# Per-edge score lookup in the edge phase: wide one-pass matmuls over two PSUM banks, with the three bf16 parts summed on the Vector engine

A Trainium2 kernel in raw Bass, reviewed for correctness before it was run.

## The reference

~~~python
import numpy as np
import jax
import jax.numpy as jnp
def _softmax(x, axis=-1):
    return jax.nn.softmax(x, axis=axis)
def _gelu(x):
    return jax.nn.gelu(x, approximate=True)
def _silu(x):
    return jax.nn.silu(x)
def _sigmoid(x):
    return jax.nn.sigmoid(x)
def _layernorm(x, axis=-1, eps=1e-05):
    m = jnp.mean(x, axis=axis, keepdims=True)
    v = jnp.var(x, axis=axis, keepdims=True)
    return (x - m) / jnp.sqrt(v + eps)
def _scatter_add(tgt, idx, src, axis=0):
    return tgt.at[idx].add(src)
def _segment_sum(src, seg, n):
    return jax.ops.segment_sum(src, seg, n)
kernel_name = 'mk_gnn_ffn_d1_gnn_r16_d39c63'
def setup_inputs(seed: int=0):
    np.random.seed(seed)
    _w = jnp.asarray
    def _rec_inputs():
        import jax
        import jax.numpy as jnp
        _gk = jax.random.key(seed)
        x = -0.000202 + 1 * jax.random.normal(jax.random.fold_in(_gk, 1), (6250, 256), jnp.float32)
        src = jax.random.randint(jax.random.fold_in(_gk, 2), (100000,), 0, 6250, jnp.int32)
        dst = jnp.minimum((6250 * jax.random.uniform(jax.random.fold_in(_gk, 3), (100000,)) ** 2.0).astype(jnp.int32), 99999)
        _o = jnp.argsort(dst, stable=True)
        src = src[_o]
        dst = dst[_o]
        return (x, src, dst)
    x, src, dst = _rec_inputs()
    def _L0_gnn_setup():
        import jax, jax.numpy as jnp
        import numpy as np
        N_NODES = 25000
        N_EDGES = 25000
        D_IN = 256
        D_OUT = 256
        HEADS = 8
        HEAD_DIM = D_OUT // HEADS
        NEG_SLOPE = 0.2
        LN_EPS = 1e-05
        def layer_norm(x, g, b):
            mu = jnp.mean(x, axis=-1, keepdims=True)
            var = jnp.mean((x - mu) ** 2, axis=-1, keepdims=True)
            return (x - mu) * jax.lax.rsqrt(var + LN_EPS) * g + b
        def gelu_tanh(x):
            c = np.sqrt(2.0 / np.pi).astype(np.float32)
            return 0.5 * x * (1.0 + jnp.tanh(c * (x + 0.044715 * x ** 3)))
        key = jax.random.key(seed)
        ks = jax.random.split(key, 16)
        s_in = 1.0 / np.sqrt(D_IN)
        s_out = 1.0 / np.sqrt(D_OUT)
        s_ff = 1.0 / np.sqrt(4 * D_OUT)
        return {'x': jax.random.normal(ks[0], (N_NODES, D_IN), jnp.float32), 'edge_index': jax.random.randint(ks[1], (2, N_EDGES), 0, N_NODES, jnp.int64), 'W': jax.random.normal(ks[2], (D_IN, HEADS * HEAD_DIM), jnp.float32) * s_in, 'att_src': jax.random.normal(ks[3], (HEADS, HEAD_DIM), jnp.float32) * s_out, 'att_dst': jax.random.normal(ks[4], (HEADS, HEAD_DIM), jnp.float32) * s_out, 'bias': jnp.zeros((D_OUT,), jnp.float32), 'W_res': jax.random.normal(ks[5], (D_IN, D_OUT), jnp.float32) * s_in, 'ln1_g': jnp.ones((D_IN,), jnp.float32), 'ln1_b': jnp.zeros((D_IN,), jnp.float32), 'ln2_g': jnp.ones((D_OUT,), jnp.float32), 'ln2_b': jnp.zeros((D_OUT,), jnp.float32), 'ffn_w1': jax.random.normal(ks[6], (D_OUT, 4 * D_OUT), jnp.float32) * s_out, 'ffn_b1': jnp.zeros((4 * D_OUT,), jnp.float32), 'ffn_w2': jax.random.normal(ks[7], (4 * D_OUT, D_OUT), jnp.float32) * s_ff, 'ffn_b2': jnp.zeros((D_OUT,), jnp.float32)}
    _L0_gnn_all = _L0_gnn_setup()
    _L0_gnn_in = {k: v for k, v in _L0_gnn_all.items() if k in ('W', 'att_src', 'att_dst', 'bias', 'W_res', 'ln1_g', 'ln1_b', 'ln2_g', 'ln2_b', 'ffn_w1', 'ffn_b1', 'ffn_w2', 'ffn_b2')}
    del _L0_gnn_all
    def _L0_ffn_setup():
        import jax, jax.numpy as jnp
        import numpy as np
        TOP_K = 2
        LN_EPS = 1e-05
        key = jax.random.key(seed)
        ks = jax.random.split(key, 8)
        B, S, D, E, H = (16, 1024, 256, 8, 1024)
        x = jax.random.normal(ks[0], (B, S, D), dtype=jnp.float32)
        Wr = jax.random.normal(ks[1], (D, E), dtype=jnp.float32) * 0.1
        br = jnp.zeros((E,), dtype=jnp.float32)
        ln_g = jnp.ones((E, D), dtype=jnp.float32)
        ln_b = jnp.zeros((E, D), dtype=jnp.float32)
        W1 = jax.random.normal(ks[2], (E, D, H), dtype=jnp.float32) * (1.0 / np.sqrt(D))
        b1 = jnp.zeros((E, H), dtype=jnp.float32)
        W2 = jax.random.normal(ks[3], (E, H, D), dtype=jnp.float32) * (1.0 / np.sqrt(H))
        b2 = jnp.zeros((E, D), dtype=jnp.float32)
        return {'x': x, 'Wr': Wr, 'br': br, 'ln_g': ln_g, 'ln_b': ln_b, 'W1': W1, 'b1': b1, 'W2': W2, 'b2': b2}
    _L0_ffn_all = _L0_ffn_setup()
    _L0_ffn_in = {k: v for k, v in _L0_ffn_all.items() if k in ('Wr', 'br', 'ln_g', 'ln_b', 'W1', 'b1', 'W2', 'b2')}
    del _L0_ffn_all
    return {'x': x, 'src': src, 'dst': dst, 'L0_gnn_W': _L0_gnn_in['W'], 'L0_gnn_att_src': _L0_gnn_in['att_src'], 'L0_gnn_att_dst': _L0_gnn_in['att_dst'], 'L0_gnn_bias': _L0_gnn_in['bias'], 'L0_gnn_W_res': _L0_gnn_in['W_res'], 'L0_gnn_ln1_g': _L0_gnn_in['ln1_g'], 'L0_gnn_ln1_b': _L0_gnn_in['ln1_b'], 'L0_gnn_ln2_g': _L0_gnn_in['ln2_g'], 'L0_gnn_ln2_b': _L0_gnn_in['ln2_b'], 'L0_gnn_ffn_w1': _L0_gnn_in['ffn_w1'], 'L0_gnn_ffn_b1': _L0_gnn_in['ffn_b1'], 'L0_gnn_ffn_w2': _L0_gnn_in['ffn_w2'], 'L0_gnn_ffn_b2': _L0_gnn_in['ffn_b2'], 'L0_ffn_Wr': _L0_ffn_in['Wr'], 'L0_ffn_br': _L0_ffn_in['br'], 'L0_ffn_ln_g': _L0_ffn_in['ln_g'], 'L0_ffn_ln_b': _L0_ffn_in['ln_b'], 'L0_ffn_W1': _L0_ffn_in['W1'], 'L0_ffn_b1': _L0_ffn_in['b1'], 'L0_ffn_W2': _L0_ffn_in['W2'], 'L0_ffn_b2': _L0_ffn_in['b2']}
def reference(x, src, dst, L0_gnn_W, L0_gnn_att_src, L0_gnn_att_dst, L0_gnn_bias, L0_gnn_W_res, L0_gnn_ln1_g, L0_gnn_ln1_b, L0_gnn_ln2_g, L0_gnn_ln2_b, L0_gnn_ffn_w1, L0_gnn_ffn_b1, L0_gnn_ffn_w2, L0_gnn_ffn_b2, L0_ffn_Wr, L0_ffn_br, L0_ffn_ln_g, L0_ffn_ln_b, L0_ffn_W1, L0_ffn_b1, L0_ffn_W2, L0_ffn_b2):
    import jax
    import jax.numpy as jnp
    def _L0_gnn_ref(x, edge_index, W, att_src, att_dst, bias, W_res, ln1_g, ln1_b, ln2_g, ln2_b, ffn_w1, ffn_b1, ffn_w2, ffn_b2):
        import jax, jax.numpy as jnp
        import numpy as np
        N_NODES = 25000
        N_EDGES = 25000
        D_IN = 256
        D_OUT = 256
        HEADS = 8
        HEAD_DIM = D_OUT // HEADS
        NEG_SLOPE = 0.2
        LN_EPS = 1e-05
        def layer_norm(x, g, b):
            mu = jnp.mean(x, axis=-1, keepdims=True)
            var = jnp.mean((x - mu) ** 2, axis=-1, keepdims=True)
            return (x - mu) * jax.lax.rsqrt(var + LN_EPS) * g + b
        def gelu_tanh(x):
            c = np.sqrt(2.0 / np.pi).astype(np.float32)
            return 0.5 * x * (1.0 + jnp.tanh(c * (x + 0.044715 * x ** 3)))
        N = x.shape[0]
        xn = layer_norm(x, ln1_g, ln1_b)
        loops = jnp.arange(N, dtype=edge_index.dtype)
        src = jnp.concatenate([edge_index[0], loops])
        dst = jnp.concatenate([edge_index[1], loops])
        h = (xn @ W).reshape(N, HEADS, HEAD_DIM)
        a_src = jnp.einsum('nhd,hd->nh', h, att_src)
        a_dst = jnp.einsum('nhd,hd->nh', h, att_dst)
        e = jax.nn.leaky_relu(a_src[src] + a_dst[dst], NEG_SLOPE)
        emax = jax.ops.segment_max(e, dst, num_segments=N)
        ee = jnp.exp(e - emax[dst])
        denom = jax.ops.segment_sum(ee, dst, num_segments=N)
        alpha = ee / denom[dst]
        msg = h[src] * alpha[:, :, None]
        agg = jax.ops.segment_sum(msg, dst, num_segments=N)
        out = agg.reshape(N, HEADS * HEAD_DIM) + xn @ W_res + bias
        out = layer_norm(out, ln2_g, ln2_b)
        ff = gelu_tanh(out @ ffn_w1 + ffn_b1) @ ffn_w2 + ffn_b2
        return out + ff
    def _L0_ffn_ref(x, Wr, br, ln_g, ln_b, W1, b1, W2, b2):
        import jax, jax.numpy as jnp
        import numpy as np
        TOP_K = 2
        LN_EPS = 1e-05
        B, S, D = x.shape
        N = B * S
        xt = x.reshape(N, D)
        logits = xt @ Wr + br
        probs = jax.nn.softmax(logits, axis=-1)
        top_p, top_idx = jax.lax.top_k(probs, TOP_K)
        weights = top_p / top_p.sum(axis=-1, keepdims=True)
        mu = xt.mean(axis=-1, keepdims=True)
        var = ((xt - mu) ** 2).mean(axis=-1, keepdims=True)
        xn = (xt - mu) * jax.lax.rsqrt(var + LN_EPS)
        xe = xn[None, :, :] * ln_g[:, None, :] + ln_b[:, None, :]
        h = jax.nn.gelu(jnp.einsum('end,edh->enh', xe, W1) + b1[:, None, :], approximate=False)
        y = jnp.einsum('enh,ehd->end', h, W2) + b2[:, None, :]
        y_tok = jnp.transpose(y, (1, 0, 2))
        sel = jnp.take_along_axis(y_tok, top_idx[:, :, None], axis=1)
        out = (weights[:, :, None] * sel).sum(axis=1)
        return out.reshape(B, S, D)
    edge_index = jnp.stack([src, dst])
    x = x + _L0_gnn_ref(_layernorm(x, axis=-1), edge_index, L0_gnn_W, L0_gnn_att_src, L0_gnn_att_dst, L0_gnn_bias, L0_gnn_W_res, L0_gnn_ln1_g, L0_gnn_ln1_b, L0_gnn_ln2_g, L0_gnn_ln2_b, L0_gnn_ffn_w1, L0_gnn_ffn_b1, L0_gnn_ffn_w2, L0_gnn_ffn_b2)
    x = x + _L0_ffn_ref(_layernorm(x, axis=-1)[None], L0_ffn_Wr, L0_ffn_br, L0_ffn_ln_g, L0_ffn_ln_b, L0_ffn_W1, L0_ffn_b1, L0_ffn_W2, L0_ffn_b2)[0]
    return x
_drawn_inputs = setup_inputs
def setup_inputs(seed=0):
    import zlib
    import numpy as np
    out = dict(_drawn_inputs(seed))
    spreads = {'L0_gnn_bias': (0.0, 0.1),
     'L0_gnn_ln1_g': (1.0, 0.2),
     'L0_gnn_ln1_b': (0.0, 0.1),
     'L0_gnn_ln2_g': (1.0, 0.2),
     'L0_gnn_ln2_b': (0.0, 0.1),
     'L0_gnn_ffn_b1': (0.0, 0.1),
     'L0_gnn_ffn_b2': (0.0, 0.1),
     'L0_ffn_br': (0.0, 0.1),
     'L0_ffn_ln_g': (1.0, 0.2),
     'L0_ffn_ln_b': (0.0, 0.1),
     'L0_ffn_b1': (0.0, 0.1),
     'L0_ffn_b2': (0.0, 0.1)}
    factors = {}
    for name, (base, spread) in spreads.items():
        noise = np.random.default_rng([zlib.crc32(name.encode()), seed]).standard_normal(out[name].shape)
        drawn = base * np.exp(spread * noise) if base else spread * noise
        out[name] = jnp.asarray(drawn.astype(out[name].dtype))
    for name, factor in factors.items():
        out[name] = (out[name] * factor).astype(out[name].dtype)
    return out
~~~

## The kernel before

This version passed the check below.

Parts that the change does not touch are left out, as marked.

~~~python
from contextlib import ExitStack
import concourse.bass as bass
from concourse import mybir
F32 = mybir.dt.float32
I32 = mybir.dt.int32
BF16 = mybir.dt.bfloat16
U32 = mybir.dt.uint32
F32R = mybir.dt.float32r
ALU = mybir.AluOpType
ACT = mybir.ActivationFunctionType
AX = mybir.AxisListType
P = 128
BIG = 1.0e30
EPS = 1e-5
SLOPE = 0.2
def build(nc, x, src, dst, gW, att_src, att_dst, g_bias, gW_res, ln1_g, ln1_b, ln2_g, ln2_b,
          f_w1, f_b1, f_w2, f_b2, Wr, br, ln_g, ln_b, W1, b1, W2, b2, out):
    N, D = x.shape
    HEADS, HD = att_src.shape
    HID = f_w1.shape[1]
    E = Wr.shape[1]
    KC = D // P
    MC = HID // P
    NT = -(-N // P)
    NB = -(-NT // 4)
    EB = 256
    NEB = dst.shape[0] // EB
    WIN = NT + 1
    GS = 8
    NG = -(-(NEB + NT - 1) // GS)
    NSTEP = NG * GS
    NK = -(-NSTEP // P)
    GT = 2 * GS
    HC = HD + 1
    AGG = HEADS * HC
    ROW = AGG + HEADS
    WROW = ROW + HEADS
    last_rows = N - (NT - 1) * P
    SLOT = 2 * P
    NS = (2 * N + E * (SLOT - 1)) // SLOT
    CAP = -(-N // SLOT) * SLOT + SLOT
    XROW = D + 1 + E
    SQ = 32
    assert SLOT // SQ * KC * SQ == 2 * D
    NGB = 4
    ctx = ExitStack()
    with ctx:
        pe, dve, act, pool, sp = nc.tensor, nc.vector, nc.scalar, nc.gpsimd, nc.sync
        def sem(name):
            return ctx.enter_context(nc.semaphore(name))
        def dram(name, shape, dt=F32):
            return nc.dram_tensor(name, shape, dt, kind="Internal").ap()
# ... lines 53 to 61 left out
        def rows_of(b):
            return slice(4 * b * P, (4 * b + tiles_of(b)) * P)
        node_table = dram("node_table", [NT * P, ROW])
        residual = dram("residual", [NT * P, D])
        turned = dram("turned", [NT, P, D])
# ... lines 67 to 70 left out
        WSZ = KC * HID
        PIECE = 512
        NPIECE = 2 * WSZ // PIECE
        split_w = dram("split_w", [E + 1, 2, P, 2 * WSZ])
        bank = [ctx.enter_context(nc.psum_tensor(f"bank{i}", [P, 512], F32)) for i in range(8)]
        def keep(name, shape, dt=F32):
            return ctx.enter_context(nc.sbuf_tensor(name, shape, dt))
# ... lines 78 to 97 left out
        def sb1(name, shape, dt=F32):
            return early.enter_context(nc.sbuf_tensor(name, shape, dt))
        OH0 = NGB * GT * ROW
        OT0 = OH0 + 2 * GT * P
        edge_mem = sb1("edge_mem", [P, OT0 + 2 * GT * P])
        def part(offset, *shape):
            return cut(edge_mem, offset, *shape)
        def half_part(offset):
            return part(offset, GT * P // 2).bitcast(BF16).rearrange("p (t n) -> p t n", n=P)
        gath = [part(i * GT * ROW, GT, ROW) for i in range(NGB)]
        onehot = [part(OH0 + i * GT * P, GT, P) for i in range(2)]
        onehot16 = [half_part(OT0 + i * GT * P // 2) for i in range(2)]
        onehot_t = [half_part(OT0 + (2 + i) * GT * P // 2) for i in range(2)]
        o = 2 * GT * ROW
        xs = [part(o + i * 4 * D, 4, D) for i in range(3)]
        o += 12 * D
# ... lines 114 to 139 left out
        rows_d = part(PB0 + 1600 + 2 * NK * EB, NK, EB + 2)
        rows_n = part(PB0 + 1600 + 3 * NK * EB + 16, NK, EB)
        rows_p = part(PB0 + 1600 + 4 * NK * EB + 16, NK * EB // 2).bitcast(BF16).rearrange("p (c e) -> p c e", e=EB)
        assert PB0 + 1600 + 4 * NK * EB + 16 + NK * EB // 2 <= OT0 + 2 * GT * P - P
        src_f = rows_i[:, :, :].bitcast(F32)
        count = sb1("count", [P, 4 * 5])
        kf, tf, wf = count[:, 0:NK], count[:, NK:2 * NK], count[:, 2 * NK:3 * NK]
        kcol = sb1("kcol", [P, NK], I32)
        iota_col = sb1("iota_col", [P, 1])
        tk_i = sb1("tk_i", [P, NK], I32)
        iota_i = part(OT0 + 2 * GT * P - P, P).bitcast(I32)
        seg_new = [sb1(f"seg_new{i}", [HEADS * GS, EB]) for i in range(2)]
        seg_last = [sb1(f"seg_last{i}", [HEADS * GS, EB]) for i in range(2)]
        seg_max = sb1("seg_max", [HEADS * GS, EB])
        asrc = sb1("asrc", [P, 2, GS, HEADS])
        cand = sb1("cand", [P, 2, GS, 3, HEADS + 1], BF16)
        cand_rest = sb1("cand_rest", [P, 2, GS, HEADS])
        old = sb1("old", [P, GS, 2 * HEADS])
        newm = sb1("newm", [P, GS, HEADS])
        nodeval = sb1("nodeval", [P, GS, 2 * HEADS])
        parts = sb1("parts", [P, GS, 3, 2 * HEADS], BF16)
        rest = sb1("rest", [P, GS, 2 * HEADS])
        shift0 = sb1("shift0", [P, GS, HEADS])
        absent = sb1("absent", [P, GS])
        whole = sb1("whole", [P, GS, HEADS + 1])
        exponent = sb1("exponent", [P, GT + GS, HEADS])
        score, scale_arg = exponent[:, 0:GT, :], exponent[:, GT:GT + GS, :]
        piece_full = [sb1(f"piece_full{i}", [P, PIECE]) for i in range(2)]
        piece_hi, piece_lo = ([sb1(f"piece_{n}{i}", [P, PIECE], F32R) for i in range(2)] for n in ("hi", "lo"))
        early.close()
        SBUF_END = 229344
        table_at = [SBUF_END]
        def sb4(name, shape, dt=F32):
            size = 4
            for d in shape[1:]:
                size *= d
            table_at[0] -= -(-size // 32) * 32
            return nc.alloc_sbuf_tensor_at(name, shape, dt, offset=table_at[0])
        per_exp = sb4("per_exp", [P, 4, E])
        slot_e = sb4("slot_e", [1, NS, E])
        slot_f = sb4("slot_f", [1, 5, NS])
        slot_i = sb4("slot_i", [1, 3, NS], I32)
        fill_at = sb4("fill_at", [1, E], I32)
        filling = sb4("filling", [P, 2, XROW])
        middle = ExitStack()
        def sb2(name, shape, dt=F32):
            return middle.enter_context(nc.sbuf_tensor(name, shape, dt))
        BUF = GT * ROW
        layer_w2 = sb2("layer_w2", [P, BUF], F32R)
# ... lines 189 to 193 left out
        fw2 = cut(layer_w2, 0, MC, 2, D)
        res_in, x_in = [[cut(layer_in, (8 * s_ + 4 * i) * D, 4, D) for i in range(2)] for s_ in range(2)]
        g2_row = cut(layer_in, 16 * D, D)
        hid_hi = cut(layer_hid, 0, MC, 512)
        layer_rounded = sb2("layer_rounded", [P, MC * 512 + 4 * KC * 512], F32R)
        hid_lo = cut(layer_rounded, 0, MC, 512)
        o = MC * 512
        out_hi, out_lo = [[cut(layer_rounded, o + (2 * s_ + i) * KC * 512, KC, 512) for s_ in range(2)] for i in range(2)]
        o += 4 * KC * 512
        layer_mem = sb2("layer_mem", [P, 16 * D + 4 * D + 2 * KC * 512 + 4 * 512 + 2 * D])
# ... lines 204 to 226 left out
        def sb3(name, shape, dt=F32):
            return late.enter_context(nc.sbuf_tensor(name, shape, dt))
        NTB = 6
        WEIGHTS = 4 * BUF
# ... lines 231 to 235 left out
        o = WEIGHTS
        ehid_hi, ehid_lo = [[cut(eround, o + (2 * s_ + i) * MC * SLOT, MC, SLOT) for i in range(2)] for s_ in range(2)]
        o += 4 * MC * SLOT
        xin_hi, xin_lo = [[cut(eround, o + (2 * s_ + i) * KC * SLOT, KC, SLOT) for i in range(2)] for s_ in range(2)]
        b2_b = cut(win_mem, 0, E, D)
        expert_mem = sb3("expert_mem", [P, 6 * XROW + 6 * D + 4 * SLOT + 2 * KC * SLOT])
# ... lines 242 to 260 left out
        stats_ready, root_ready, normed = sem("stats_ready"), sem("root_ready"), sem("normed")
        x_turned, xnT_ready = sem("x_turned"), sem("xnT_ready")
        h_made, h_kept, table_written = sem("h_made"), sem("h_kept"), sem("table_written")
        turned_stored = [sem(f"turned_stored{i}") for i in range(2)]
        res_consts, res_made, res_kept = sem("res_consts"), sem("res_made"), sem("res_kept")
        xn_loaded, residual_written = [[sem(f"{n}{i}") for i in range(2)] for n in ("xn_loaded", "residual_written")]
        prep_loaded, steps_located, win_spread = sem("prep_loaded"), sem("steps_located"), sem("win_spread")
        firsts_ready, firsts_spread = sem("firsts_ready"), sem("firsts_spread")
        rows_gathered, new_ready, last_ready = sem("rows_gathered"), sem("new_ready"), sem("last_ready")
        steps_stored, places_made, place_rows_stored = sem("steps_stored"), sem("places_made"), sem("place_rows_stored")
        cols_turned, cols_copied, src_as_float = sem("cols_turned"), sem("cols_copied"), sem("src_as_float")
        gathered = [sem(f"gathered{i}") for i in range(NGB)]
        seg_loaded = [sem(f"seg_loaded{i}") for i in range(2)]
        oh_ready, oht_ready, oh_wide = sem("oh_ready"), sem("oht_ready"), sem("oh_wide")
        oht_step = sem("oht_step")
        places_loaded = [sem(f"places_loaded{i}") for i in range(2)]
        asrc_ready, asrc_turned = sem("asrc_ready"), sem("asrc_turned")
        scanned, masked = sem("scanned"), sem("masked")
        cand_turned, cand_high, cand_left, cand_middle, cand_split = (
            sem(n) for n in ("cand_turned", "cand_high", "cand_left", "cand_middle", "cand_split"))
        maxima_made, maxima_read = sem("maxima_made"), sem("maxima_read")
        scale_taken, parts_ready = sem("scale_taken"), sem("parts_ready")
        edge_vals, scored, weights_ready, weighted = sem("edge_vals"), sem("scored"), sem("weights_ready"), sem("weighted")
        summed, added = sem("summed"), sem("added")
        edge_setup = sem("edge_setup")
        piece_loaded, piece_stored = ([sem(f"{n}{i}") for i in range(2)] for n in ("piece_loaded", "piece_stored"))
        piece_high, piece_low = sem("piece_high"), sem("piece_low")
        n_const = KC + 4
        def nodes_sp():
            load_x(0)
            for k in range(KC):
                sp.dma_start(Wc[:, k, 0:D], gW[k * P:(k + 1) * P, :]).then_inc(const_loaded, 16)
            for s, vec in enumerate((att_src, att_dst)):
                sp.dma_start(att[:, s, :], vec.rearrange("h d -> (h d)").unsqueeze(0).to_broadcast([P, D])).then_inc(const_loaded, 16)
            prep_sp(0)
            with nc.allow_non_contiguous_dma(reason="a few small vectors, one element per partition"):
                sp.dma_start(g1[:, 0, :], ln1_g.rearrange("(k p) -> p k", p=P)).then_inc(const_loaded, 16)
                sp.dma_start(g1[:, 1, :], ln1_b.rearrange("(k p) -> p k", p=P)).then_inc(const_loaded, 16)
            load_x(1)
            load_x(2)
            for i in range(1, NB + 2):
                if i == NB - 2:
                    load_x(NB - 1)
                if i <= NB:
                    store_turned(i - 1)
                if i + 2 < NB - 1:
                    load_x(i + 2)
                if i >= 2:
                    store_table(i - 2)
# ... lines 310 to 316 left out
        def store_table(b):
# ... lines 318 to 320 left out
            sp.dma_start(node_table[rows_of(b), :].rearrange("(t p) c -> p t c", p=P),
                         win[:, 4 * b:4 * b + n, 0:ROW]).then_inc(table_written, 16)
        def turned_all(eng):
            eng.wait_ge(turned_stored[0], 16 * KC * ((NB + 1) // 2))
# ... lines 325 to 343 left out
        def stats_of(srcs, which):
            stats, mv, _ = norm_bufs[which]
            n = len(srcs)
            for j, xt in enumerate(srcs):
                t = step(dve.bn_stats(stats[:, j, :], xt))
            dve.wait_ge(dve_step, t)
# ... lines 350 to 353 left out
        def normalize(j, to, xt, which):
            _, mv, rstd = norm_bufs[which]
            return dve.tensor_scalar(to, xt, mv[:, j, 0:1], rstd[:, j:j + 1], ALU.subtract, ALU.mult)
        def inverse_root(n, which):
            _, mv, rstd = norm_bufs[which]
            return pool.tensor_tensor(rstd[:, 0:n], mv[:, 0:n, 1], neg_half[:, 0:n], ALU.pow)
        def nodes_dve():
# ... lines 361 to 364 left out
            dve.tensor_copy(ident16[:, :], ident[:, :]).then_inc(dve_const, 1)
            dve.memset(win[:, :, 0:AGG].rearrange("p w (h c) -> p w h c", c=HC)[:, :, :, HD:HC], 1.0).then_inc(win_set, 1)
            dve.wait_ge(win_set, 1)
            dve.memset(win[:, NT, :], 0.0).then_inc(win_set, 1)
# ... lines 369 to 382 left out
        def attention_columns():
            dve.wait_ge(const_loaded, 16 * n_const)
            for k in range(KC):
                for s in range(2):
# ... lines 387 to 389 left out
                    ins = dve.tensor_reduce(Wc[:, k, D + s * HEADS:D + (s + 1) * HEADS],
                                            att_tmp.rearrange("p (h d) -> p h d", d=HD), AX.X, ALU.add)
                    if last:
                        ins.then_inc(win_set, 1)
# ... lines 394 to 459 left out
        def nodes_act():
            for i in range(NB + 2):
# ... lines 462 to 472 left out
                if i >= 2:
                    b = i - 2
                    act.wait_ge(win_set, 2)
                    for j in range(tiles_of(b)):
                        w = 4 * b + j
                        act.wait_ge(h_made, w + 1)
                        act.copy(win[:, w, 0:AGG].rearrange("p (h c) -> p h c", c=HC)[:, :, 0:HD],
                                 bank[2 + w % 3][:, 0:D].rearrange("p (h d) -> p h d", d=HD))
                        act.copy(win[:, w, AGG:WROW], bank[2 + w % 3][:, D:D + 2 * HEADS]).then_inc(h_kept, 1)
        dst_rows = dst.rearrange("(b e) -> b e", e=EB)
        src_rows = src.rearrange("(b e) -> b e", e=EB)
        COLS = (7, 8, 10)
        GATHER_AT = (3, 4)
        assert NK * P <= 512
        COUNT_AT = (2, 3)
# ... lines 488 to 499 left out
        def prep_pool(i):
# ... lines 501 to 504 left out
            if i in GATHER_AT:
                pool.wait_ge(steps_located, 1)
                half = -(-NK // 2)
                for c in (range(half), range(half, NK))[GATHER_AT.index(i)]:
                    at = bass.IndirectOffsetOnAxis(ap=tk_i[:, c:c + 1], axis=0)
                    pool.indirect_dma_start(rows_i[:, c, :], None, dst_rows, at).then_inc(rows_gathered, 16)
                    pool.indirect_dma_start(rows_s[:, c, :].bitcast(I32), None, src_rows, at).then_inc(rows_gathered, 16)
        def prep_pe(i):
            if i == 0:
                pe.wait_ge(firsts_ready, 1)
                pe.wait_ge(pool_const, 7)
                pe.matmul(bank[7][:, 0:NEB], ones[0:1, :], first_w[0:1, :], start=True, stop=True).then_inc(firsts_spread, 1)
            if i == 4:
                pe.wait_ge(steps_located, 2)
                for c in range(NK):
                    ins = pe.matmul(bank[7][0:1, c * P:(c + 1) * P], wf[:, c:c + 1], ident[:, :], start=True, stop=True)
                ins.then_inc(win_spread, 1)
            if i in COLS:
# ... lines 523 to 535 left out
        def prep_dve(i):
# ... lines 537 to 546 left out
            if i in COUNT_AT:
                if i == COUNT_AT[0]:
# ... lines 549 to 551 left out
                    dve.wait_ge(firsts_spread, 1)
                half = -(-NK // 2)
                for c in (range(half), range(half, NK))[COUNT_AT.index(i)]:
                    t = step(dve.tensor_scalar(le, bank[7][:, 0:NEB], kf[:, c:c + 1], None, ALU.is_le))
                    dve.wait_ge(dve_step, t)
                    t = step(dve.tensor_reduce(tf[:, c:c + 1], le, AX.X, ALU.add))
                    dve.wait_ge(dve_step, t)
            if i == COUNT_AT[1]:
                t = step(dve.tensor_scalar(tf, tf, -1.0, None, ALU.add))
                dve.wait_ge(dve_step, t)
                dve.tensor_copy(tk_i[:, :], tf).then_inc(steps_located, 1)
                t = step(dve.tensor_tensor(wf, kf, tf, ALU.subtract))
                dve.wait_ge(dve_step, t)
                dve.tensor_scalar(kf, wf, float(P), None, ALU.mult).then_inc(steps_located, 1)
                dve.wait_ge(steps_located, 2)
            if i == 9:
# ... lines 568 to 571 left out
                dve.wait_ge(dve_step, t)
                t = step(dve.tensor_tensor(win_delta[:, :, :], wr, wr[:, :, 0:1].to_broadcast([1, NG, GS]), ALU.subtract))
                dve.wait_ge(dve_step, t)
                t = step(dve.tensor_tensor(win_delta[:, :, :], win_delta[:, :, :], win_shift[:, :, :], ALU.logical_shift_left))
                dve.wait_ge(dve_step, t)
                for half in (GS // 2, GS // 4, GS // 8):
                    t = step(dve.tensor_tensor(win_delta[:, :, 0:half], win_delta[:, :, 0:half], win_delta[:, :, half:2 * half], ALU.bitwise_or))
                    dve.wait_ge(dve_step, t)
                step(dve.tensor_tensor(win_word[:, :], wr[:, :, 0], win_delta[:, :, 0], ALU.bitwise_or))
            if i == 6:
                dve.wait_ge(rows_gathered, 16 * 2 * NK)
                t = step(dve.memset(rows_d[:, :, :], -1.0e6))
                dve.wait_ge(dve_step, t)
                for c in range(NK):
                    t = step(dve.tensor_scalar(rows_d[:, c, 1:EB + 1], rows_i[:, c, :], kf[:, c:c + 1], None, ALU.subtract))
                dve.wait_ge(dve_step, t)
                dve.tensor_copy(src_f, rows_s.bitcast(I32)).then_inc(src_as_float, 1)
                dve.tensor_copy(rows_p, rows_d[:, :, 1:EB + 1]).then_inc(places_made, 1)
                for c in range(NK):
                    t = step(dve.tensor_tensor(rows_n[:, c, :], rows_d[:, c, 1:EB + 1], rows_d[:, c, 0:EB], ALU.not_equal))
                dve.wait_ge(dve_step, t)
                dve.tensor_scalar(rows_n, rows_n, -BIG, None, ALU.mult).then_inc(new_ready, 1)
            if i in COLS:
                target = (src_col, dst_col, last_col)[COLS.index(i)]
                for j in range(2):
                    dve.wait_ge(cols_turned, 2 * COLS.index(i) + j + 1)
                    dve.tensor_copy(target[:, :, j], bank[5 + j][:, 0:NK * P]).then_inc(cols_copied, 1)
            if i == 9:
                dve.wait_ge(steps_stored, 16)
                for c in range(NK):
                    ins = dve.tensor_tensor(rows_n[:, c, :], rows_d[:, c, 1:EB + 1], rows_d[:, c, 2:EB + 2], ALU.not_equal)
                ins.then_inc(last_ready, 1)
        b_asrc, b_cand = bank[0], bank[0]
        b_edge = bank[1][:, 0:GT * 2 * HEADS].rearrange("p (t c) -> p t c", c=2 * HEADS)
        b_ms = bank[7][:, 0:GS * 3 * (HEADS + 1)].rearrange("p (k i c) -> p k i c", i=3, c=HEADS + 1)
        b_exp = bank[2][:, 0:(GT + GS) * HEADS].rearrange("p (t h) -> p t h", h=HEADS)
        wgt, scale = b_exp[:, 0:GT, :], b_exp[:, GT:GT + GS, :]
        b_res = bank[3][:, 0:D]
        assert NT < NG
        n_small = 1 + KC + 3 + 3 * E
        n_table = 16 * NB
        QUART = GT // 4
        LATE = [(3 * QUART + k, 3 * QUART + k + 1) for k in range(QUART)]
        PIECES_M = [(0, QUART), (QUART, 2 * QUART), (2 * QUART, 3 * QUART)] + LATE
        NM = len(PIECES_M)
        def piece_of(t):
            return next(m for m, (a, z) in enumerate(PIECES_M) if a <= t < z)
        W_pieces = [[w[e].rearrange("(k p) c -> p k c", p=P) for e in range(E)] + [f.rearrange("(k p) c -> p k c", p=P)]
                    for w, f in ((W1, f_w1), (W2, f_w2))]
        N_PIECES = (E + 1) * NPIECE
        def pieces_of(g):
            return range(N_PIECES * g // (NG - 2), N_PIECES * (g + 1) // (NG - 2)) if 0 <= g < NG - 2 else range(0)
        def piece_at(i):
            e, q = (i // NPIECE + E) % (E + 1), i % NPIECE
            return e, q // (NPIECE // 2), q % (NPIECE // 2)
        def load_piece(i):
            e, which, q = piece_at(i)
            columns = (HID, D)[which]
# ... lines 630 to 663 left out
        def edges_pool():
            pool.wait_ge(table_written, n_table)
            pool.wait_ge(cols_copied, 2 * 3)
            for g in range(NG):
                if g == 2:
                    turned_all(pool)
                for t in range(GT):
                    if g >= 2 and t % QUART == 0:
                        if t == QUART:
# ... lines 673 to 734 left out
        def residual_product(w):
# ... lines 736 to 740 left out
            for k in range(KC):
                pe.matmul(b_res, xn_in[w % 2][:, k * P:(k + 1) * P], Wres[:, k, :], start=(k == 0), stop=False)
            pe.matmul(b_res, ones[0:1, :], bias_row[0:1, :], start=False, stop=True).then_inc(res_made, 1)
        def keep_residual(w):
            act.wait_ge(res_made, w + 1)
# ... lines 746 to 748 left out
        def edges_act():
# ... lines 750 to 753 left out
            for g in range(-1, NG + 1):
                n = g + 1
                if n < NG:
                    gb = gath[n % NGB].rearrange("p (k j) c -> p k j c", j=2)
                    act.wait_ge(gathered[n % NGB], 16 * GT * (n // NGB + 1))
                    if n >= 1:
                        act.wait_ge(asrc_turned, n)
                    act.copy(asrc[:, :, :, :], gb[:, :, :, AGG:ROW].rearrange("p k j h -> p j k h")).then_inc(asrc_ready, 1)
                    o16 = onehot16[n % 2]
                    if n >= 2:
                        act.wait_ge(maxima_made, n - 1)
                        act.wait_ge(oh_wide, n - 1)
                    for t in range(GT):
                        k = n * GS + t // 2
                        ins = act.activation(o16[:, t, :], iota16[:, :], ACT.Abs, scale=-1.0, bias=dst_col[:, k, t % 2:t % 2 + 1])
                    ins.then_inc(act_step, 1)
                    act.wait_ge(act_step, n + 1)
                    act.activation(o16, o16, ACT.Relu, scale=-1.0, bias=ones[:, 0:1]).then_inc(oh_ready, 1)
                    oht = onehot_t[n % 2].rearrange("p t n -> p (t n)")
                    act.wait_ge(places_loaded[n % 2], 16 * (n // 2 + 1))
                    act.activation(oht, oht, ACT.Abs, scale=-1.0, bias=iota_col[:, 0:1]).then_inc(oht_step, 1)
# ... lines 775 to 788 left out
                if 0 <= g < NG:
                    act.wait_ge(scale_taken, g + 1)
                    act.wait_ge(scored, g + 1)
                    if g >= 1:
                        act.wait_ge(weighted, NM * g)
# ... lines 794 to 803 left out
        def edges_pe():
            pe.wait_ge(edge_setup, 1)
            pe.wait_ge(cols_copied, 2 * 3)
            pe.wait_ge(h_kept, NT)
            pe.wait_ge(xnT_ready, KC * NB)
            pe.wait_ge(dve_const, 3)
            for g in range(-1, NG + 1):
                n = g + 1
                if g >= 1:
                    for k in range(GS):
                        sum_step(g - 1, k)
                        if k == 1 and g - 1 < NT:
                            residual_product(g - 1)
                if n < NG:
                    pe.wait_ge(asrc_ready, n + 1)
                    if n >= 1:
                        pe.wait_ge(cand_left, n)
                    for j in range(2):
                        ins = pe.transpose(b_asrc[0:HEADS * GS, j * P:(j + 1) * P], asrc[:, j, :, :].rearrange("p k h -> p (k h)"), ident[:, :])
                    ins.then_inc(asrc_turned, 1)
                if 0 <= g < NG:
                    pe.wait_ge(parts_ready, g + 1)
                    pe.wait_ge(oht_ready, g + 1)
                    if g >= 1:
                        pe.wait_ge(scored, g)
                    for t in range(GT):
                        for i in range(3):
                            ins = pe.matmul(b_edge[:, t, :], onehot_t[g % 2][:, t, :], parts[:, t // 2, i, :],
                                            start=(i == 0), stop=(i == 2))
                    ins.then_inc(edge_vals, 1)
                if n < NG:
                    pe.wait_ge(masked, n + 1)
                    for j in range(2):
                        ins = pe.transpose(b_cand[:, EB + j * 64:EB + (j + 1) * 64], seg_max[:, j * P:(j + 1) * P], ident[0:64, 0:64])
                    ins.then_inc(cand_turned, 1)
                if n < NG:
                    o16 = onehot16[n % 2]
                    pe.wait_ge(oh_ready, n + 1)
                    pe.wait_ge(cand_split, n + 1)
                    if n >= 1:
                        pe.wait_ge(maxima_read, n)
                    if g >= 0:
                        pe.wait_ge(scored, g + 1)
                    for k in range(GS):
                        for j in range(2):
                            ins = pe.matmul(b_ms[:, k, :, :].rearrange("p i c -> p (i c)"), o16[:, 2 * k + j, :],
                                            cand[:, j, k, :, :].rearrange("p i c -> p (i c)"), start=(j == 0), stop=(j == 1))
                    ins.then_inc(maxima_made, 1)
        def sum_step(g, k):
            at = g * GS + k
            if k == 0:
                pe.wait_ge(oh_wide, g + 1)
            if k == 0 or piece_of(2 * k + 1) != piece_of(2 * k - 1):
# ... lines 857 to 859 left out
            for j in range(2):
                ins = pe.matmul(bank[4 + at % 3][:, 0:AGG], onehot[g % 2][:, 2 * k + j, :], gath[g % NGB][:, 2 * k + j, 0:AGG],
                                start=(j == 0), stop=(j == 1))
            ins.then_inc(summed, 1)
        def edges_dve():
# ... lines 865 to 872 left out
            def node_chain(g):
                window(g, 0)
                dve.wait_ge(maxima_made, g + 1)
                dve.tensor_reduce(whole[:, :, :], b_ms.rearrange("p k i c -> p k c i"), AX.X, ALU.add).then_inc(maxima_read, 1)
                dve.wait_ge(maxima_read, g + 1)
                t = step(dve.tensor_scalar(absent[:, :], whole[:, :, HEADS], BIG, -BIG, ALU.mult, ALU.add))
                dve.wait_ge(dve_step, t)
                t = step(dve.tensor_tensor(newm[:, :, :], whole[:, :, 0:HEADS], absent[:, :].unsqueeze(2).to_broadcast([P, GS, HEADS]), ALU.add))
                for k in range(GS):
                    w = window(g, k)
                    dve.wait_ge(dve_step, t)
                    t = step(dve.tensor_copy(old[:, k, :], win[:, w, AGG:WROW]))
                    yield
                    dve.wait_ge(dve_step, t)
                    t = step(dve.tensor_tensor(win[:, w, AGG:ROW], win[:, w, AGG:ROW], newm[:, k, :], ALU.max))
                    yield
                dve.wait_ge(dve_step, t)
# ... lines 890 to 902 left out
                dve.wait_ge(dve_step, t)
                t = step(dve.tensor_copy(parts[:, :, 0, :], nodeval[:, :, :]))
                if g >= 1:
                    dve.wait_ge(weights_ready, g)
                dve.tensor_tensor(scale_arg, shift0[:, :, :], nodeval[:, :, HEADS:2 * HEADS], ALU.subtract).then_inc(scale_taken, 1)
                yield
                dve.wait_ge(dve_step, t)
                t = step(dve.tensor_tensor(rest[:, :, :], nodeval[:, :, :], parts[:, :, 0, :], ALU.subtract))
                yield
                dve.wait_ge(dve_step, t)
                t = step(dve.tensor_copy(parts[:, :, 1, :], rest[:, :, :]))
                yield
                dve.wait_ge(dve_step, t)
                dve.tensor_tensor(parts[:, :, 2, :], rest[:, :, :], parts[:, :, 1, :], ALU.subtract).then_inc(parts_ready, 1)
            def messages(g, m):
                first_, end = PIECES_M[m]
                r = slice(first_, end)
                rows_ = gath[g % NGB][:, r, 0:AGG].rearrange("p t (h c) -> p t h c", c=HC)
                if m == 0:
                    dve.wait_ge(weights_ready, g + 1)
                dve.tensor_tensor(rows_, rows_, wgt[:, r, :].unsqueeze(3).to_broadcast([P, end - first_, HEADS, HC]), ALU.mult).then_inc(weighted, 1)
            dve.memset(cand[:, :, :, 1:3, HEADS:HEADS + 1], 0.0).then_inc(edge_setup, 1)
            dve.wait_ge(table_written, n_table)
            dve.wait_ge(steps_stored, 32)
            dve.wait_ge(dve_step, dve_steps[0])
            for g in range(-1, NG + 1):
                n = g + 1
                if g >= 0:
                    small = node_chain(g) if g < NG else iter(())
                    next(small, None)
                    for k in range(GS if g >= 1 else 0):
# ... lines 934 to 937 left out
                        w = window(p, k)
                        acc = win[:, w, 0:AGG]
                        acc_h = acc.rearrange("p (h c) -> p h c", c=HC)
                        if at:
                            dve.wait_ge(added, at)
                        t_scaled = step(dve.tensor_tensor(acc_h, acc_h, scale[:, k, :].unsqueeze(2).to_broadcast([P, HEADS, HC]), ALU.mult))
                        next(small, None)
                        dve.wait_ge(dve_step, t_scaled)
                        dve.wait_ge(summed, at + 1)
                        dve.tensor_tensor(acc, acc, bank[4 + at % 3][:, 0:AGG], ALU.add).then_inc(added, 1)
                        next(small, None)
                    for _ in small:
                        pass
                if n < NG:
                    for i in pieces_of(n):
                        low_piece(i)
                    dve.wait_ge(asrc_turned, n + 1)
                    dve.wait_ge(seg_loaded[n % 2], 32 * (n // 2 + 1))
                    if n >= 1:
                        dve.wait_ge(cand_turned, n)
                    dve.tensor_tensor_scan(seg_max[:, :], seg_new[n % 2][:, :], b_asrc[0:HEADS * GS, 0:EB], -BIG, ALU.add, ALU.max).then_inc(scanned, 1)
                    dve.wait_ge(scanned, n + 1)
                    dve.tensor_tensor(seg_max[:, :], seg_max[:, :], seg_last[n % 2][:, :], ALU.mult).then_inc(masked, 1)
                if 0 <= g < NG:
                    gb = gath[g % NGB]
                    dve.wait_ge(edge_vals, g + 1)
                    dve.wait_ge(gathered[g % NGB], 16 * GT * (g // NGB + 1))
                    t = step(dve.tensor_tensor(score[:, :, :], gb[:, :, AGG:ROW], b_edge[:, :, 0:HEADS], ALU.add))
                    dve.wait_ge(dve_step, t)
                    t = step(dve.scalar_tensor_tensor(score[:, :, :], score[:, :, :], SLOPE, score[:, :, :], ALU.mult, ALU.max))
                    dve.wait_ge(dve_step, t)
                    dve.tensor_tensor(score[:, :, :], score[:, :, :], b_edge[:, :, HEADS:2 * HEADS], ALU.subtract).then_inc(scored, 1)
                if n < NG:
                    values = b_cand[:, EB:EB + P].rearrange("p (j k h) -> p j k h", j=2, k=GS)
                    dve.wait_ge(cand_high, n + 1)
                    dve.tensor_tensor(cand_rest[:, :, :, :], values, cand[:, :, :, 0, 0:HEADS], ALU.subtract).then_inc(cand_left, 1)
                if 0 <= g < NG:
                    messages(g, 0)
                if n < NG:
                    dve.wait_ge(cand_middle, n + 1)
                    dve.tensor_tensor(cand[:, :, :, 2, 0:HEADS], cand_rest[:, :, :, :], cand[:, :, :, 1, 0:HEADS], ALU.subtract).then_inc(cand_split, 1)
                if 0 <= g < NG:
                    messages(g, 1)
                    messages(g, 2)
        w1_loaded, w2_loaded, layer_vectors = sem("w1_loaded"), sem("w2_loaded"), sem("layer_vectors")
        layer_pool, layer_dve = sem("layer_pool"), sem("layer_dve")
        res_loaded, rows_loaded, x1_written, dispatched = (
            [sem(f"{n}{i}") for i in range(2)] for n in ("res_loaded", "rows_loaded", "x1_written", "dispatched"))
        tail2_cleared = sem("tail2_cleared")
        m_stats, m_root, m_scaled, z_stats, z_root, z_scaled = (
            sem(n) for n in ("m_stats", "m_root", "m_scaled", "z_stats", "z_root", "z_scaled"))
        res_used, merged, out_turned, outT_ready, out_split, base_ready = (
            sem(n) for n in ("res_used", "merged", "out_turned", "outT_ready", "out_split", "base_ready"))
        hid_made, hid_ready, hid_low, ff_made, x1_ready = (
            sem(n) for n in ("hid_made", "hid_ready", "hid_low", "ff_made", "x1_ready"))
        z_ready, z_used, z_turned, zT_ready = sem("z_ready"), sem("z_used"), sem("z_turned"), sem("zT_ready")
# ... lines 994 to 1000 left out
        HID_BANK = (2, 3, 7)
# ... lines 1002 to 1012 left out
        END_TILES = NT - 4 * (NB - 2)
# ... lines 1014 to 1020 left out
        def low(eng, lo, full, hi):
            return eng.tensor_tensor(lo, full, hi.bitcast(F32), ALU.subtract)
        def split_product(out_ap, stationary, moving, start, stop):
            (s_hi, s_lo), (m_hi, m_lo) = stationary, moving
# ... lines 1025 to 1027 left out
        def wide_product(out_ap, stationary, moving, start, stop):
# ... lines 1029 to 1031 left out
            if start:
                pe.matmul(out_ap, s_hi, both_, start=True, stop=False)
                return pe.matmul(out_ap[:, 0:n], s_lo, high, start=False, stop=stop)
            pe.matmul(out_ap[:, 0:n], s_lo, high, start=False, stop=False)
# ... lines 1036 to 1299 left out
        def layer_dve_program():
# ... lines 1301 to 1375 left out
            def gates_shift(b):
# ... lines 1377 to 1382 left out
                v(dve.tensor_reduce(tok[:, 0, 0:n], p, AX.X, ALU.max))
                dve.tensor_tensor(p, p, tok[:, 0, 0:n].unsqueeze(2).to_broadcast([P, n, E]), ALU.subtract).then_inc(probs_shifted, 1)
            def gates_top(b):
                n = batch_tiles(b)
# ... lines 1387 to 1651 left out
        SCALE_AT = 5
        IN_LOADS = P // SQ + 1
# ... lines 1654 to 1754 left out
_INS = ["x", "src", "dst", "L0_gnn_W", "L0_gnn_att_src", "L0_gnn_att_dst", "L0_gnn_bias", "L0_gnn_W_res",
# ... lines 1756 to 1758 left out
def kernel(**inputs):
# ... lines 1760 to 1764 left out
    for name in _INS:
# ... lines 1766 to 1769 left out
        args.append(nc.dram_tensor(f"in_{name}", a.shape, mybir.dt.from_np(a.dtype), kind="ExternalInput").ap())
    rows, columns = inputs["x"].shape
    shape = (-(-rows // P) * P + 2 * P, columns)
    args.append(nc.dram_tensor("out", shape, F32, kind="ExternalOutput").ap())
# ... lines 1774 to 1777 left out
~~~

## The change

Each edge tile used to fetch its destination values with three accumulating bf16 matmuls of 16 columns, one per split part. The new code issues a single 48-column matmul per tile, so each one-hot is loaded once and the PE instruction count for this step falls from 48 to 16 per group. The 16 tiles need 768 columns, so ten go to bank 1 and six to the free columns of bank 2, behind the exponentials. The Vector engine then sums the three parts into an SBUF tile `edge_sum`, and a new semaphore `edge_read` releases the PSUM space to the next group.

~~~diff
--- before.py
+++ after.py
@@ -160,8 +160,9 @@
         parts = sb1("parts", [P, GS, 3, 2 * HEADS], BF16)
         rest = sb1("rest", [P, GS, 2 * HEADS])
         shift0 = sb1("shift0", [P, GS, HEADS])
         absent = sb1("absent", [P, GS])
+        edge_sum = sb1("edge_sum", [P, GT, 2 * HEADS])
         whole = sb1("whole", [P, GS, HEADS + 1])
         exponent = sb1("exponent", [P, GT + GS, HEADS])
         score, scale_arg = exponent[:, 0:GT, :], exponent[:, GT:GT + GS, :]
         piece_full = [sb1(f"piece_full{i}", [P, PIECE]) for i in range(2)]
@@ -281,9 +282,9 @@
         maxima_made, maxima_read = sem("maxima_made"), sem("maxima_read")
         scale_taken, parts_ready = sem("scale_taken"), sem("parts_ready")
         edge_vals, scored, weights_ready, weighted = sem("edge_vals"), sem("scored"), sem("weights_ready"), sem("weighted")
         summed, added = sem("summed"), sem("added")
-        edge_setup = sem("edge_setup")
+        edge_setup, edge_read = sem("edge_setup"), sem("edge_read")
         piece_loaded, piece_stored = ([sem(f"{n}{i}") for i in range(2)] for n in ("piece_loaded", "piece_stored"))
         piece_high, piece_low = sem("piece_high"), sem("piece_low")
         n_const = KC + 4
         def nodes_sp():
@@ -601,9 +602,13 @@
                 for c in range(NK):
                     ins = dve.tensor_tensor(rows_n[:, c, :], rows_d[:, c, 1:EB + 1], rows_d[:, c, 2:EB + 2], ALU.not_equal)
                 ins.then_inc(last_ready, 1)
         b_asrc, b_cand = bank[0], bank[0]
-        b_edge = bank[1][:, 0:GT * 2 * HEADS].rearrange("p (t c) -> p t c", c=2 * HEADS)
+        WIDE = 3 * 2 * HEADS
+        HALVES = [(0, 512 // WIDE), (512 // WIDE, GT)]
+        e_at = [0, (GT + GS) * HEADS]
+        b_edge = [bank[1 + s_][:, e_at[s_]:e_at[s_] + (z - a) * WIDE].rearrange("p (t i c) -> p t i c", i=3, c=2 * HEADS)
+                  for s_, (a, z) in enumerate(HALVES)]
         b_ms = bank[7][:, 0:GS * 3 * (HEADS + 1)].rearrange("p (k i c) -> p k i c", i=3, c=HEADS + 1)
         b_exp = bank[2][:, 0:(GT + GS) * HEADS].rearrange("p (t h) -> p t h", h=HEADS)
         wgt, scale = b_exp[:, 0:GT, :], b_exp[:, GT:GT + GS, :]
         b_res = bank[3][:, 0:D]
@@ -824,13 +829,13 @@
                 if 0 <= g < NG:
                     pe.wait_ge(parts_ready, g + 1)
                     pe.wait_ge(oht_ready, g + 1)
                     if g >= 1:
-                        pe.wait_ge(scored, g)
-                    for t in range(GT):
-                        for i in range(3):
-                            ins = pe.matmul(b_edge[:, t, :], onehot_t[g % 2][:, t, :], parts[:, t // 2, i, :],
-                                            start=(i == 0), stop=(i == 2))
+                        pe.wait_ge(edge_read, g)
+                    for half, (a, z) in enumerate(HALVES):
+                        for t in range(a, z):
+                            ins = pe.matmul(b_edge[half][:, t - a, :, :].rearrange("p i c -> p (i c)"), onehot_t[g % 2][:, t, :],
+                                            parts[:, t // 2, :, :].rearrange("p i c -> p (i c)"), start=True, stop=True)
                     ins.then_inc(edge_vals, 1)
                 if n < NG:
                     pe.wait_ge(masked, n + 1)
                     for j in range(2):
@@ -960,14 +965,21 @@
                     dve.tensor_tensor(seg_max[:, :], seg_max[:, :], seg_last[n % 2][:, :], ALU.mult).then_inc(masked, 1)
                 if 0 <= g < NG:
                     gb = gath[g % NGB]
                     dve.wait_ge(edge_vals, g + 1)
+                    for half, (a, z) in enumerate(HALVES):
+                        ins = dve.tensor_reduce(edge_sum[:, a:z, :], b_edge[half].rearrange("p t i c -> p t c i"), AX.X, ALU.add)
+                        if half == 0:
+                            t = step(ins)
+                    ins.then_inc(edge_read, 1)
                     dve.wait_ge(gathered[g % NGB], 16 * GT * (g // NGB + 1))
-                    t = step(dve.tensor_tensor(score[:, :, :], gb[:, :, AGG:ROW], b_edge[:, :, 0:HEADS], ALU.add))
+                    dve.wait_ge(dve_step, t)
+                    dve.wait_ge(edge_read, g + 1)
+                    t = step(dve.tensor_tensor(score[:, :, :], gb[:, :, AGG:ROW], edge_sum[:, :, 0:HEADS], ALU.add))
                     dve.wait_ge(dve_step, t)
                     t = step(dve.scalar_tensor_tensor(score[:, :, :], score[:, :, :], SLOPE, score[:, :, :], ALU.mult, ALU.max))
                     dve.wait_ge(dve_step, t)
-                    dve.tensor_tensor(score[:, :, :], score[:, :, :], b_edge[:, :, HEADS:2 * HEADS], ALU.subtract).then_inc(scored, 1)
+                    dve.tensor_tensor(score[:, :, :], score[:, :, :], edge_sum[:, :, HEADS:2 * HEADS], ALU.subtract).then_inc(scored, 1)
                 if n < NG:
                     values = b_cand[:, EB:EB + P].rearrange("p (j k h) -> p j k h", j=2, k=GS)
                     dve.wait_ge(cand_high, n + 1)
                     dve.tensor_tensor(cand_rest[:, :, :, :], values, cand[:, :, :, 0, 0:HEADS], ALU.subtract).then_inc(cand_left, 1)
~~~

## The check

The check is the build for the chip, then a run in the instruction-level simulator with its race detector on. The run must end, and the outputs must be finite and agree with the reference within bounds. The ways it can end:

A. it passes
B. a data race: two accesses to the same memory (SBUF, PSUM or DRAM) that nothing orders, a PSUM bank conflict among them
C. a semaphore race: a wait that different increments can meet, or an increment or clear that is not ordered with a wait and can change what the wait sees
D. deadlock or hang: instructions wait on each other for ever, whether the build finds the cycle, the simulator stops, or the run times out
E. NaN or inf turns up in an output or on the way
F. wrong values: finite, but they differ from the reference by more than the check allows
G. a read of memory that was never written or still holds another tile's data, or an access out of bounds
H. the build refuses the kernel: no space, an operand or instruction that the hardware rules do not allow, or a check of the builder such as low-precision accumulation
I. the chip stops the program with an error

## The review, before the run

Sizes used: GT=16, GS=8, HEADS=8, so WIDE=48 and HALVES=[(0,10),(10,16)].

**Bank 2 sharing (least trusted place).** `b_edge[1]` is bank 2 columns 192:480. `b_exp` is columns 0:192 of the same bank. The PSUM page of the Trainium skill says different engines collide on a shared bank and quadrant even at disjoint columns, so every pair needs an order.
- ACT exp(g-1) against PE matmul(g): `messages(g-1, 0)` waits `weights_ready`. PE runs all of `sum_step(g-1, k)` first, and these wait for the weighted rows. The exp is therefore finished.
- DVE reads of `wgt` for g-1, late pieces included: PE's k=7 sum needs tile 15, the last piece, so all `weighted` increments of g-1 have arrived.
- DVE reads of `scale` for g-1: these sit in DVE's k loop of trip g, interleaved with `node_chain(g)`. PE waits `parts_ready, g + 1`, which is raised in the generator's final segment.
  - The chain has at least 16+3 yields, so that segment is number 20 or later.
  - The visible `next` calls number 1+2·8=17, and the one after the k=7 scale read is the 16th.
  - `parts_ready` therefore follows every scale read. `dve.wait_ge(dve_step, t_scaled)` has also confirmed the last read complete.
- PE matmul(g) against DVE: between `parts_ready` and `wait_ge(edge_vals, g + 1)` DVE touches only SBUF and bank 0.
- ACT exp(g) waits `scored, g + 1`, which follows both reductions. The node phase's use of bank 2 is closed by `pe.wait_ge(h_kept, NT)`.

**Bank 1 and `edge_read`.** There is one increment per g in 0..NG-1, on the second reduction. PE waits for g before group g, and DVE waits for g+1 before using the sums. The first half is covered by in-order completion, which the kernel already relies on (`ins.then_inc(last_ready, 1)`), and by its own `step`. PE's maxima step in the preceding trip also still waits `scored`, so dropping that wait before the edge matmuls loses no order.

**Accumulation bits.** Every new matmul has `start=True, stop=True`, so nothing accumulates. Clearing bank 2's bits keeps its data, and no open accumulation group lives there. The `wgt` and `scale` of g are written by ACT after matmul(g).

**Shapes.** Bank 1 uses 10·48=480 columns. Bank 2 ends at 192+288=480. Both are under 512, and no matmul crosses a bank. `parts[:, t // 2, :, :]` flattens to 48 contiguous bf16 columns in (i, c) order, matching the output view. The reduction view `p t i c -> p t c i` reduces i=3 into `[P, 10, 16]` and `[P, 6, 16]`, as the existing `whole` reduction does. All 16 rows of `edge_sum` are written before they are read.

**Hazards on `edge_sum`.** The read waits `dve_step` and `edge_read`. The next group's overwrite is on the same engine, many completed waits later. The score operations now take two SBUF inputs, both starting at partition 0.

**Numerics.** The one-hot selects a single node, so each product is exact. The three parts are added in fp32, as PSUM did before. The output is fp32.

**Space.** `edge_sum` adds 1 KiB. The small early tensors from `count` on, which lie after `edge_mem`, total about 24.4 KB. The aliasing `layer_mem` takes 38.9 KB after the same 102,400 bytes. The 1 KiB shift moves the early tensors allocated after `edge_sum` against `layer_mem`. One more semaphore should fit, although the full count is not visible.

**Deadlock.** DVE's scan needs `asrc_turned`, which PE issues before the edge matmuls. PE's edge matmuls need only `parts_ready`, `oht_ready` and the older `edge_read`. No new cycle appears.

The remaining risk lies in omitted lines: extra yields or `next` calls, or an unseen user of bank 2.

Chances: A 0.88, B 0.05, C 0.01, D 0.01, E 0.005, F 0.02, G 0.005, H 0.015, I 0.005.

Forecast: A

## The result

The version passed the check. It also gave the right result on a Trainium2 chip.

## Why

The run passed with the race detector on, and the chip gave the right result. No run with a part left out is shown, so every slip named below is reasoning and not run.

**Two users of bank 2.** `b_exp` fills columns 0:192 and `b_edge[1]` fills columns 192:480 of the same bank. Disjoint columns are not enough. The Trainium skill's page "PSUM — Partial Sum Buffer" says two engines conflict over a bank and 32-partition quadrant, whatever the columns. So PE, ACT and DVE must take turns, and the change rests on these four orders:

- Exponentials of g-1 and DVE's reads of `wgt` for g-1, then PE's matmuls of g. In PE's code the `sum_step(g - 1, k)` calls come before the edge matmuls. They need weighted rows, and `messages` waits `weights_ready` for its first piece. PE's own wait on `weighted` is presumably in the omitted lines of `sum_step`.
- DVE's reads of `scale` for g-1, then PE's matmuls of g. PE waits `parts_ready, g + 1`. The visible `node_chain` has 16 + 3 yields before that increment, which puts it in segment 20 or later. By the visible `next` calls, one before the loop and two per k, 1 + 7·2 = 15 segments have run when the k = 7 read is issued.
- PE's matmuls of g, then DVE's reductions: `dve.wait_ge(edge_vals, g + 1)`. The increment is on the last matmul, and the PE completes matmuls in program order.
- DVE's reductions, then ACT's exponentials of g: `act.wait_ge(scored, g + 1)`. The increment comes after both reductions.

Had `parts_ready` come in segment 15 or earlier, by the same count, PE could have written bank 2 while DVE still read `scale`: a bank conflict.

**Releasing the halves.** `edge_read` rises once per group, on the second reduction, and PE waits for g before group g. The release is also held by an older wait. In loop trip g-1 the maxima step waits `scored` at (g-1)+1 = g. That increment follows the waits on both reductions, so both halves are closed for PE explicitly.

**`edge_sum` on one engine.** The score add reads what two preceding DVE instructions wrote. `dve.wait_ge(dve_step, t)` covers tiles 0 to 9, and `dve.wait_ge(edge_read, g + 1)` covers tiles 10 to 15. Without the second, nothing orders the add after the second reduction's write, a same-engine read after write.

**Bank limits.** 16·48 = 768 columns exceed the 512 of a bank. The split gives 480 columns in bank 1 and columns 192:480 in bank 2, so no output crosses a bank. Starting at column 192 with eight tiles would end at 576, past the bank.

**Written bits.** Each matmul has `start=True, stop=True` and its own columns. Clearing the bank's bits leaves earlier data in place, and no later edge matmul adds onto it. Keeping the old accumulating flags would have had no purpose, since the parts now lie side by side.

**Numerics.** Output columns are in (i, c) order, as `parts[:, t // 2, :, :]` flattens. The view `p t i c -> p t c i` puts the three parts innermost for `AX.X`. The one-hot picks at most one node, and the three parts add in fp32, as they did in PSUM before. A reduction without that view would have summed over c.

**Not settled.** Omitted lines hold the wait inside `sum_step`, the late message pieces, part of `node_chain` and the exponential itself. Hidden `yield` or `next` calls would change the margin counted above. The runs agree with the order and do not show how wide the margin is. Nothing shown tells whether the change is faster.

## On a chip

A simulator pass, even with a race detector that counts PSUM bank conflicts, is not a run at the chip's own timing; the Trainium skill's page "PSUM — Partial Sum Buffer" says the chip does not arbitrate, and that colliding reads can be wrong near the edge of the overlap even without an error. Here the chip gave the right result, which agrees with the orders in the code but, for timings other than those that ran, rests on those orders.

## The review in hindsight

The forecast of A was right. The deciding step was treating bank 2 as one resource, "so every pair needs an order", and then closing each pair of engines by a wait. The `scale` reads were closed by counting generator segments against `next` calls, an order that does not show in any single wait.

One step is loosely argued. For PE's reuse of the first half, the review cites in-order completion "and by its own `step`". That step raises `dve_step`, which the printed PE code does not wait on, so it reaches PE through DVE's own `dve.wait_ge(dve_step, t)` and later increments such as `scored`. An explicit cover for PE is the `scored` wait in the previous trip's maxima step, which the review names next but only as an order that was not lost. The conclusion is unaffected.

## What to carry to other kernels

When a matmul output moves into the free columns of a PSUM bank that other engines use, check every pair of engines on that whole bank, because disjoint columns do not prevent a conflict. List each writer and reader over one trip and the next, and name the wait between them; where a generator interleaves the instructions, count its segments. When an accumulation in PSUM becomes a sum on the Vector engine, check also that the new SBUF result is waited for before the same engine reads it.
